# A change to a kernel

A Trainium2 kernel in Tile. Each change is traced through the code before it is run; then its result is given, and at the end why.

## The inputs

The reference program's inputs, by name, type and shape:

~~~text
x: float32 [2708, 512]
adj: float32 [2708, 2708]
L0_gnn_W: float32 [512, 512]
L0_gnn_b: float32 [512]
L2_gnn_W_sa: float32 [512, 512]
L2_gnn_a_sa: float32 [1, 1024]
L2_gnn_W_gcnb: float32 [512, 512]
L2_gnn_b_gcnb: float32 [512]
L2_gnn_Wa: float32 [1, 1024]
L2_gnn_ba: float32 [1]
L2_gnn_Wb: float32 [1, 1024]
L2_gnn_bb: float32 [1]
L3_gnn_weight: float32 [512, 512]
~~~

## The kernel

This version passes the check below. Parts that the changes do not touch are left out, as marked.

~~~python
from contextlib import ExitStack, contextmanager
import concourse.bass as bass
import concourse.tile as tile
from concourse import mybir
from concourse.masks import make_identity
from concourse._compat import with_exitstack
F32 = mybir.dt.float32
F32R = mybir.dt.float32r
BF16 = mybir.dt.bfloat16
F16 = mybir.dt.float16
I32 = mybir.dt.int32
AF = mybir.ActivationFunctionType
ALU = mybir.AluOpType
AX = mybir.AxisListType
PSUM = bass.MemoryType.PSUM
DRAM = bass.MemoryType.DRAM
P = 128
LN_EPS = 1e-5
HEAD_EPS = 1e-12
# ... lines 20 to 23 left out
ROOM = (0, 9, 8, 7, 7, 6, 6, 6, 5, 5, 5, 5, 5, 4, 4, 4, 4, 4, 4, 4, 4, 1)
DIRECT = {1: (0, 1), 2: (0,), 3: (0,), 5: (0,), 8: (0,), 9: (0,),
          13: (0,), 14: (0,), 15: (0,), 16: (0,), 17: (0,)}
GROUPS = (
# ... lines 28 to 51 left out
):
    nc = tc.nc
    N, D = x.shape
# ... lines 55 to 62 left out
    def rows(b: int) -> int:
        return min(P, N - b * P)
# ... lines 65 to 72 left out
    PER_LAYER = NG * NPART
    const = ctx.enter_context(tc.tile_pool(name="const", bufs=1))
# ... lines 75 to 78 left out
    small = ctx.enter_context(tc.tile_pool(name="small", bufs=4))
    ps_mm = ctx.enter_context(tc.tile_pool(name="ps_mm", bufs=6, space=PSUM))
# ... lines 81 to 85 left out
    ident = const.tile([P, P], F32, name="ident")
# ... lines 87 to 93 left out
    neg_half = const.tile([P, 1], F32, name="neg_half")
# ... lines 95 to 103 left out
    row_sum = const.tile([P, NB], F32, name="row_sum")
    row_cnt = const.tile([P, NB], F32, name="row_cnt")
    dinv = const.tile([P, NB], F32, name="dinv")
    head = const.tile([P, NB], F32, name="head")
    rdeg = const.tile([P, NB], F32, name="rdeg")
# ... lines 109 to 129 left out
    def run_layer(layer: int, products, prep, finish):
        base = layer * PER_LAYER
        ready = {}
        acc = {}
        for k in range(PER_LAYER):
# ... lines 135 to 140 left out
            if part == 0:
                acc = {
                    b: [ps_mm.tile([P, D], F32, tag="mm", name=f"l{layer}_{n}_{b}") for n in products]
# ... lines 144 to 164 left out
        ps = ps_sm.tile([P, KC, P], dt, tag="sm", name=f"{name}p{b}")
# ... lines 166 to 172 left out
        ps = ps_mm.tile([P, D], F32, tag="mm", name=f"{name}{b}")
# ... lines 174 to 179 left out
        for b0_ in range(0, NB, KC):
# ... lines 181 to 202 left out
    with tc.tile_pool(name="pre0", bufs=1) as pre:
        w0 = pre.tile([P, KC, D], F32, name="w0")
        weights(w0, w0_t)
        for b in range(NB):
            m = rows(b)
            nc.scalar.dma_start(fb[b][:m], x[b * P : b * P + m, :])
            ar = pre.tile([P, N], F32, tag="arow", name=f"arow{b}", bufs=2)
# ... lines 210 to 213 left out
            nc.vector.tensor_scalar(
                ar[:m], ar[:m], 0.0, 0.0, op0=ALU.is_gt, op1=ALU.add,
                accum_out=row_cnt[:m, b : b + 1],
# ... lines 217 to 223 left out
        nc.vector.tensor_scalar(head, head, HEAD_EPS, None, op0=ALU.max)
        nc.vector.reciprocal(head, head)
        nc.vector.tensor_tensor(rdeg, row_cnt, head, op=ALU.mult)
        nc.vector.tensor_tensor(rdeg, rdeg, row_sum, op=ALU.add)
# ... lines 228 to 237 left out
    with tc.tile_pool(name="l1", bufs=1) as l1:
        head_row = l1.tile([P, N], F32, name="head_row")
# ... lines 240 to 259 left out
    with tc.tile_pool(name="l2", bufs=1) as l2:
        sl_row = l2.tile([P, N], F32, name="sl_row")
        with tc.tile_pool(name="pre2", bufs=1) as pre:
# ... lines 263 to 298 left out
        with tc.tile_pool(name="main2", bufs=2) as main:
# ... lines 300 to 368 left out
    with tc.tile_pool(name="pre3", bufs=1) as pre:
# ... lines 370 to 407 left out
def sparse_layers(ctx, tc, x, adj, adj_t, w0_t, b0, w_sa, a_sa, w_gcnb, b_gcnb, wa, ba, wb, bb, w3_t,
                  out, over):
    nc = tc.nc
    N, D = x.shape
# ... lines 412 to 415 left out
    def rows(b: int) -> int:
        return min(P, N - b * P)
# ... lines 418 to 421 left out
    const = ctx.enter_context(tc.tile_pool(name="s_const", bufs=1))
    feat = ctx.enter_context(tc.tile_pool(name="s_feat", bufs=1))
    small = ctx.enter_context(tc.tile_pool(name="s_small", bufs=4))
# ... lines 425 to 431 left out
    index_of = {
        g[0]: const.tile([P, sum(ROOM[b] for b in g)], I32, tag=f"i{g[0]}", name=f"i{g[0]}")
        for g in GROUPS
    }
    at_of = {b: sum(ROOM[c] for c in g if c < b) for g in GROUPS for b in g}
    index = {
        b: index_of[g[0]][:, at_of[b] : at_of[b] + ROOM[b]] for g in GROUPS for b in g
# ... lines 439 to 443 left out
    ident = const.tile([P, P], F32, name="s_ident")
    make_identity(nc, ident)
# ... lines 446 to 449 left out
    neg_half = const.tile([P, 1], F32, name="s_neg_half")
    nc.vector.memset(neg_half, -0.5)
    row_sum = const.tile([P, NB], F32, name="s_row_sum")
    nc.vector.memset(row_sum, 1.0)
    dinv = const.tile([P, NB], F32, name="s_dinv")
    rdeg = const.tile([P, NB], F32, name="s_rdeg")
# ... lines 456 to 458 left out
    dia_own = const.tile([P, NB], F32, name="s_dia_own")
    nc.vector.memset(dia_own, 0.0)
    dia_pos = const.tile([P, NB], F32, name="s_dia_pos")
    own0 = const.tile([P, NB], F32, name="s_own0")
    own1 = const.tile([P, NB], F32, name="s_own1")
    head0_row = const.tile([P, P], F32, name="s_head0_row")
# ... lines 465 to 477 left out
    def in_order():
# ... lines 479 to 481 left out
        start = next(k for k in reversed(range(len(traced))) if traced[k] is last) + 1
# ... lines 483 to 493 left out
    def rsqrt_of(dst, v, m: int, n: int, name: str):
        r = small.tile([P, 2, 4], F32, tag="rsqs", name=f"rsqs_{name}")
        r0, r1 = r[:m, 0, :n], r[:m, 1, :n]
        nc.scalar.activation(r0, v, AF.Sqrt)
        nc.vector.reciprocal(r0, r0)
# ... lines 499 to 504 left out
        nc.vector.tensor_tensor(dst, r0, r1, op=ALU.mult)
    def layernorm(dst, t, m: int, name: str, on_pool: bool = False, on_act: bool = False):
        st = small.tile([P, 6], F32, tag="st", name=f"st_{name}")
        nc.vector.bn_stats(st[:m], t[:m])
        mv = small.tile([P, 2], F32, tag="mv", name=f"mv_{name}")
        nc.vector.bn_aggr(mv[:m], st[:m])
        rs = small.tile([P, 2], F32, tag="rs", name=f"rs_{name}")
        nc.vector.tensor_scalar(mv[:m, 1:2], mv[:m, 1:2], LN_EPS, None, op0=ALU.add)
        if on_pool:
            nc.gpsimd.tensor_tensor(rs[:m, 0:1], mv[:m, 1:2], neg_half[:m], op=ALU.pow)
        else:
            rsqrt_of(rs[:m, 0:1], mv[:m, 1:2], m, 1, name)
        if on_act:
# ... lines 518 to 520 left out
            return nc.scalar.activation(
                dst, t[:m], AF.Identity, bias=rs[:m, 1:2], scale=rs[:m, 0:1]
            )
        return nc.vector.tensor_scalar(
            dst, t[:m], mv[:m, 0:1], rs[:m, 0:1], op0=ALU.subtract, op1=ALU.mult
        )
    l01_ps = ctx.enter_context(ExitStack())
    ps_mm = l01_ps.enter_context(tc.tile_pool(name="s_ps_mm", bufs=2, reuse_waits="tile", space=PSUM))
    l0_ps = ctx.enter_context(ExitStack())
    ps_t = l0_ps.enter_context(
        tc.tile_pool(name="s_ps_t", bufs=1, side="right", reuse_waits="tile", space=PSUM)
    )
    ps_s = l0_ps.enter_context(
        tc.tile_pool(name="s_ps_s", bufs=1, side="right", reuse_waits="tile", space=PSUM)
    )
    l01 = ctx.enter_context(ExitStack())
    heads = l01.enter_context(tc.tile_pool(name="s_heads", bufs=1, reuse_waits="tile"))
    head_row = heads.tile([P, N], F32, name="s_head_row")
    with tc.tile_pool(name="s_pre", bufs=1) as pre:
        TM = max(ROOM)
        TS = max(sum(ROOM[b] for b in g) for g in GROUPS)
        GM = max(len(g) for g in GROUPS)
        NT = NB + 3
        CUT = (NB // 2) * P
        arows = {}
# ... lines 546 to 548 left out
        def load(b: int):
            m = rows(b)
            arows[b] = []
            for c0, c1 in ((0, CUT), (CUT, N)):
                ar = pre.tile([P, CUT], F32, tag="arow", name=f"arow{b}_{c0}", bufs=4)
                nc.sync.dma_start(ar[:m, : c1 - c0], adj[b * P : b * P + m, c0:c1])
                arows[b].append(ar[:m, : c1 - c0])
        def load_x(b: int):
            m = rows(b)
            nc.sync.dma_start(place_of_x(b)[:m, :D], x[b * P : b * P + m, :])
            nc.sync.dma_start(packed[0][:m, b, :], adj_t[b * P : b * P + m, 0:P])
        arrival = [b for g in GROUPS for b in g] + [0]
        for b in arrival[:2]:
            load(b)
            load_x(b)
# ... lines 564 to 567 left out
        for d in (y_rows, x1_rows, x2_rows, xw_rows):
            z = zero.bitcast(F16)[:, :P] if d is xw_rows else zero
            nc.scalar.dma_start(
                d[PAD:, :D].rearrange("p (k i) -> p k i", i=P),
                z[:, None, :].to_broadcast([P, KC, P]),
# ... lines 573 to 580 left out
        nc.gpsimd.affine_select(
            out=tri, in_=tri, pattern=[[1, P]], compare_op=ALU.is_gt, fill=0.0, base=0,
# ... lines 583 to 585 left out
        nc.gpsimd.affine_select(
            out=step, in_=ident, pattern=[[1, P]], compare_op=ALU.not_equal, fill=-1.0,
            base=-1, channel_multiplier=-1,
        )
        off_dia = pre.tile([P, P], BF16, name="s_off_dia")
        nc.vector.tensor_scalar(off_dia, ident, 0.0, None, op0=ALU.is_equal)
        slot = pre.tile([P, TM * P], mybir.dt.int16, name="s_slot")
        nc.gpsimd.iota(slot, pattern=[[1, TM * P]], base=0, channel_multiplier=0)
        turn_i = pre.tile([P, TM], I32, name="s_turn_i")
        nc.gpsimd.iota(turn_i, pattern=[[P, TM]], base=1, channel_multiplier=1)
        order = pre.tile([P, TM], F32, name="s_order")
        nc.vector.tensor_copy(order, turn_i)
        start_i = pre.tile([P, NB], I32, name="s_start_i")
        nc.gpsimd.iota(start_i, pattern=[[P, NB]], base=-PAD, channel_multiplier=0)
        start = pre.tile([P, NB], F32, name="s_start")
        nc.vector.tensor_copy(start, start_i)
        lane_i = pre.tile([P, GM], I32, name="s_lane_i")
        nc.gpsimd.iota(lane_i, pattern=[[0, GM]], base=0, channel_multiplier=1)
        lane = pre.tile([P, GM], BF16, name="s_lane")
        nc.vector.tensor_copy(lane, lane_i)
        keep = pre.tile([P, GM, NB], BF16, name="s_keep")
        nc.vector.memset(keep, 1.0)
        nc.vector.memset(keep[:, :, 0:1], 0.0)
        def sum_rows(b: int):
            m = rows(b)
            for h, ar in enumerate(arows[b]):
                unused = pre.tile([P, CUT], mybir.dt.uint8, tag="unused", name=f"unused{b}_{h}", bufs=1)
                nc.scalar.activation(
                    unused[:m, : ar.shape[1]], ar, AF.Copy, accum_out=row_sums[:m, b, h : h + 1]
                )
        def degree(b: int):
            m = rows(b)
            deg = small.tile([P, 1], F32, tag="deg", name=f"deg{b}")
# ... lines 619 to 625 stand in the diff
            g = group_of[b]
            i = g.index(b)
            m = rows(b)
            if i == 0:
                find = ps_s.tile([P, D], F32, tag="find", name=f"find{b}", bufs=2)
                n = len(g)
                search[g] = {
                    "hits": find[:, : n * NB].rearrange("p (g s) -> p g s", g=n),
                    "before": find[:, n * NB : n * (NB + 1)],
                    "diff": find[:, D // 2 : D // 2 + n * NT],
                }
            mask = pre.tile([P, NB * P], BF16, tag="mask", name=f"mask{b}", bufs=2)
            nc.vector.memset(mask[:, N:], 0.0)
            for ar, c0 in zip(arows[b], (0, CUT)):
                nc.vector.tensor_scalar(
                    mask[:m, c0 : c0 + ar.shape[1]], ar, 0.0, None, op0=ALU.not_equal
                )
                own = b * P - c0
                if own_by_itself(b) and 0 <= own < ar.shape[1]:
                    nc.vector.scalar_tensor_tensor(
                        mask[:m, b * P : b * P + m], ar[:, own : own + m], 0.0, off_dia[:m, :m],
                        op0=ALU.not_equal, op1=ALU.mult,
                    )
                    scr = small.tile([P, P], F32, tag="dia", name=f"dia{b}", bufs=1)
                    nc.vector.scalar_tensor_tensor(
                        scr[:m, :m], ar[:, own : own + m], 1.0, ident[:m, :m],
                        op0=ALU.mult, op1=ALU.mult, accum_out=dia[:m, b : b + 1],
# ... lines 653 to 659 stand in the diff
                    start=True, stop=True,
                )
        def own_diagonal(b: int):
            if own_by_itself(b):
                g, m = group_of[b], rows(b)
                nc.vector.scalar_tensor_tensor(
                    dia_own[:m, b : b + 1], search[g]["hits"][:m, g.index(b), b : b + 1], 0.0,
                    dia[:m, b : b + 1], op0=ALU.is_equal, op1=ALU.mult,
                )
        def count(g):
            b0_, G = g[0], len(g)
            hit = small.tile([P, GM, NB], BF16, tag="hit", name=f"hit{b0_}")
            nc.vector.tensor_scalar(hit[:, :G], search[g]["hits"], 0.0, None, op0=ALU.is_gt)
            turn = small.tile([P, GM, NB], F32, tag="turn", name=f"turn{b0_}")
            nc.vector.tensor_tensor_scan(
                turn[:, :G].rearrange("p g s -> p (g s)"),
                keep[:, :G].rearrange("p g s -> p (g s)"),
                hit[:, :G].rearrange("p g s -> p (g s)"), 0.0, op0=ALU.mult, op1=ALU.add,
            )
            nc.vector.tensor_copy(found[:, b0_ : b0_ + G], turn[:, :G, NB - 1])
            table = small.tile([P, GM, NT], BF16, tag="table", name=f"table{b0_}")
            nc.vector.tensor_tensor(table[:, :G, :NB], turn[:, :G], hit[:, :G], op=ALU.mult)
            nc.vector.tensor_copy(table[:, :G, NB + 2], lane[:, :G])
            search[g].update(table=table)
        def count_partitions(g):
            b0_, G = g[0], len(g)
            nc.tensor.matmul(
                search[g]["before"], tri, found[:, b0_ : b0_ + G], start=True, stop=True
            )
        def steps_of(g):
            b0_, G = g[0], len(g)
            table, diff = search[g]["table"], search[g]["diff"]
            base = small.tile([P, 2, GM], F32, tag="base", name=f"base{b0_}")
            nc.vector.tensor_copy(base[:, 0, :G], search[g]["before"])
            nc.vector.tensor_scalar(
                base[:, 1, :G], base[:, 0, :G], WHOLE128, WHOLE128, op0=ALU.add, op1=ALU.subtract
            )
            nc.vector.tensor_copy(table[:, :G, NB], base[:, 1, :G])
            nc.vector.tensor_tensor(
                table[:, :G, NB + 1], base[:, 0, :G], base[:, 1, :G], op=ALU.subtract
            )
            nc.tensor.matmul(
                diff, step, table[:, :G].rearrange("p g c -> p (g c)"), start=True, stop=True
            )
            search[g]["base"] = base
        def look_up(g):
            b0_, G = g[0], len(g)
            base, diff = search[g]["base"], search[g]["diff"]
            steps = small.tile([P, GM, NT], BF16, tag="steps", name=f"steps{b0_}")
            nc.scalar.copy(steps[:, :G], diff.rearrange("p (g c) -> p g c", g=G))
# ... lines 710 to 725 stand in the diff
            search[g]["looked"] = lv
        def keep_looked(g):
            T = sum(ROOM[b] for b in g)
            look = pre.tile([P, TS, NT], F32, tag="look", name=f"look{g[0]}", bufs=2)
            nc.scalar.copy(look[:, :T], search[g]["looked"])
            search[g]["look"] = look
        def list_nodes(g):
            b0_ = g[0]
            T = sum(ROOM[b] for b in g)
            look = search.pop(g)["look"]
            own = small.tile([P, TS], F32, tag="turns", name=f"turns{b0_}")
            at = 0
            for b in g:
                nc.vector.tensor_tensor(
                    own[:, at : at + ROOM[b]], order[:, : ROOM[b]],
                    look[:, at : at + ROOM[b], NB], op=ALU.subtract,
                )
                at += ROOM[b]
            nc.vector.tensor_tensor(own[:, :T], own[:, :T], look[:, :T, NB + 1], op=ALU.subtract)
            col = look[:, :T, :NB]
            nc.vector.tensor_tensor(
                col, col, own[:, :T, None].to_broadcast([P, T, NB]), op=ALU.is_equal
            )
            nc.vector.tensor_tensor(
                col, col, start[:, None, :].to_broadcast([P, T, NB]), op=ALU.mult
            )
            nc.vector.tensor_reduce(own[:, :T, None], col, axis=AX.X, op=ALU.add)
            nc.vector.scalar_tensor_tensor(
                index_of[b0_][:, :T], own[:, :T], float(PAD), look[:, :T, NB + 2],
                op0=ALU.add, op1=ALU.add,
            )
            row_at = small.tile([P, TS], I32, tag="row_at", name=f"row_at{b0_}")
            nc.vector.tensor_scalar(
                row_at[:, :T], index_of[b0_][:, :T], N - 1, None, op0=ALU.min
            )
            at = 0
            for b in g:
                m = rows(b)
                for i, j in enumerate(direct(b)):
                    nc.sync.dma_start(
                        packed[b][:, i, :], adj_t[j * P : (j + 1) * P, b * P : b * P + m]
                    )
                for t in range(ROOM[b]):
                    to_fetch.append((b, t, row_at[:, at + t : at + t + 1]))
                at += ROOM[b]
        to_fetch = []
        def fetch(n: int):
            for b, t, row in to_fetch[:n]:
                nc.gpsimd.indirect_dma_start(
                    out=packed[b][:, t + len(direct(b)), :], out_offset=None, in_=adj_t,
                    in_offset=bass.IndirectOffsetOnAxis(ap=row, axis=0), element_offset=b * P,
                )
            del to_fetch[:n]
        sum0 = ps_mm.tile([P, D], F32, tag="sum0", name="l0_0", bufs=1)
        summed = []
        x_t, y_of = {}, {}
        def transpose_x(b: int):
            m = rows(b)
            xr = place_of_x(b)
# ... lines 785 to 790 stand in the diff
        def project0(b: int):
            m = rows(b)
            xt = x_t.pop(b)
            ps = ps_mm.tile([P, D], F32, tag="mm", name=f"y{b}")
            for k in range(KC):
# ... lines 796 to 801 stand in the diff
            y_of[b] = y
        def fold(b: int):
            m = rows(b)
            y, xr = y_of[b], place_of_x(b)
            nc.vector.scalar_tensor_tensor(
                own0[:m, b : b + 1], dia_own[:m, b : b + 1], 1.0, dinv[:m, b : b + 1],
                op0=ALU.add, op1=ALU.mult,
            )
            nc.vector.tensor_tensor(xr[:m, :D], xr[:m, :D], b0_row[:m], op=ALU.add)
            nc.vector.scalar_tensor_tensor(
                xr[:m, :D], y[:m, :D], own0[:m, b : b + 1], xr[:m, :D], op0=ALU.mult, op1=ALU.add
            )
        def grow0(b: int):
            y, m = y_of.pop(b), rows(b)
            nc.tensor.matmul(
                sum0, packed[0][:m, b, :], y[:m, :D], start=(not summed),
# ... lines 818 to 836 stand in the diff
                row_sum[:m, b0_ : b0_ + n], row_sums[:m, b0_ : b0_ + n, 0],
                row_sums[:m, b0_ : b0_ + n, 1], op=ALU.add,
            )
        counts_of = {}
        def count_positive(g, pool, ps):
            b0_, G, m = g[0], len(g), rows(g[0])
            hr = ps.tile([P, D], F32, tag="find" if ps is ps_s else "sum1", name=f"hr{b0_}",
                         bufs=2 if ps is ps_s else 1)
            cnt = hr[:, D - GM :]
            counts_of[g] = hr
            at = slice(b0_, b0_ + G)
            nc.vector.tensor_scalar(
                dia_pos[:m, at], dia_own[:m, at], 0.0, None, op0=ALU.is_gt
            )
            for k, b in enumerate(g):
                n, nd = tiles(b), len(direct(b))
                valid = small.tile([P, TM], BF16, tag="valid", name=f"valid{b}")
                nc.vector.tensor_scalar(valid[:, : ROOM[b]], index[b], PAD, None, op0=ALU.is_lt)
                pos = pool.tile([P, TM + 2, P], BF16, tag="pos", name=f"pos{b}", bufs=1)
                nc.vector.tensor_scalar(pos[:, :n, :m], packed[b], 0.0, None, op0=ALU.is_gt)
                for i in range(n):
                    nc.tensor.matmul(
                        cnt[:m, k : k + 1], pos[:, i, :m],
# ... lines 860 to 952 stand in the diff
        tot = ps_s.tile([P, D], F32, tag="find", name="tot", bufs=2)
        nc.tensor.matmul(tot[0:1, :NB], ones, found, start=True, stop=True)
        n_over = const.tile([1, 1], F32, name="s_n_over")
        nc.vector.tensor_tensor(room, tot[0:1, :NB], room, op=ALU.is_gt)
        nc.vector.tensor_reduce(n_over, room, axis=AX.X, op=ALU.add)
    work = ctx.enter_context(tc.tile_pool(name="s_work", bufs=2, side="right", reuse_waits="tile"))
    w2 = ctx.enter_context(ExitStack())
    wp = w2.enter_context(tc.tile_pool(name="s_w2", bufs=1, side="right", reuse_waits="tile"))
    wsa = wp.tile([P, KC, D], F32, name="s_wsa")
    bw = wp.tile([P, KC, D], BF16, name="s_bw")
    vr_row = wp.tile([P, D], F32, name="s_vr_row")
# ... lines 964 to 967 left out
    sum1 = ps_mm.tile([P, D], F32, tag="sum1", name="l1_0", bufs=1)
    with tc.tile_pool(name="s_l0", bufs=10, reuse_waits="tile") as lp:
        a_row = lp.tile([P, 2, D], F32, tag="a_row", name="s_a_row", bufs=1)
        vec = lp.tile([P, 2, KC], F32, tag="vec", name="s_vec", bufs=1)
# ... lines 972 to 977 left out
        def attention_columns(s: int):
            for k in range(KC):
                scr = lp.tile([P, D], F32, tag="scr", name=f"scr{s}_{k}", bufs=1)
                nc.vector.scalar_tensor_tensor(
                    scr, wsa[:, k, :], 1.0, a_row[:, s, :], op0=ALU.mult, op1=ALU.mult,
                    accum_out=vec[:, s, k : k + 1],
                )
        def attention_rows():
            for s, row in enumerate((vl_row, vr_row)):
                pv = ps_t.tile([P, KC, P], F32, tag="t", name=f"pv{s}")
                for k in range(KC):
                    nc.tensor.transpose(
                        pv[:, k, :], vec[:, s, k : k + 1].to_broadcast([P, P]), ident
                    )
                nc.scalar.copy(row.rearrange("p (k i) -> p k i", i=P), pv)
        def signs(k: int):
            w3 = work.tile([P, D], F32, tag="xb", name=f"s_w3_{k}")
            nc.scalar.dma_start(w3, w3_t[k * P : (k + 1) * P, :])
            neg = lp.tile([P, D], F32, tag="scr", name=f"s_neg{k}", bufs=1)
            nc.vector.tensor_scalar(neg, w3, 0.0, None, op0=ALU.is_lt)
            nc.vector.scalar_tensor_tensor(
                bw[:, k, :], w3, 0.0, neg, op0=ALU.is_gt, op1=ALU.subtract
            )
        nc.vector.memset(own1[:, 0:1], 1.0)
        grown1 = []
        def grow1(j: int):
            r = rows(j)
            inc = lp.tile([P, P], F32, tag="inc0", name=f"inc0_{j}", bufs=2)
            a = packed[0][:r, j, :]
            nc.vector.scalar_tensor_tensor(
                inc[:r], a, 0.0, head0_row[:r], op0=ALU.is_gt, op1=ALU.mult
            )
            nc.vector.tensor_tensor(inc[:r], inc[:r], a, op=ALU.add)
            nc.tensor.matmul(
                sum1, inc[:r], (f[j] if j else first[1])[:r, :D], start=(not grown1),
                stop=(len(grown1) == NB - 1),
            )
            grown1.append(j)
        between = {
            2: [attention_loads], 4: [lambda: attention_columns(0)],
            5: [lambda: attention_columns(1)], 6: [attention_rows],
# ... lines 1019 to 1027 stand in the diff
                src = [
                    gathered(lp, D, y_rows, b, t) for t in range(ROOM[b])
                ]
                dsrc = []
                for i, j in enumerate(direct(b)):
                    if j == b:
                        own = lp.tile([P, D], F32, tag="own", name=f"y_own{b}", bufs=1)
                        nc.sync.dma_start(own[:m], y_rows[b * P : b * P + m, :])
                        dsrc.append(own)
                    else:
                        dsrc.append(first[0])
                src = dsrc + src
                ps = ps_mm.tile([P, D], F32, tag="mm", name=f"l0_{b}")
                for i, moving in enumerate(src):
# ... lines 1042 to 1051 left out
            nc.vector.scalar_tensor_tensor(
                t[:m], ps[:m], dinv[:m, b : b + 1], old[:m, :D], op0=ALU.mult, op1=ALU.add
# ... lines 1054 to 1056 left out
            for step_ in between.get(at, []):
# ... lines 1058 to 1077 left out
    ps_acc = l2_ps.enter_context(
        tc.tile_pool(name="s_ps_acc", bufs=2, side="right", reuse_waits="tile", space=PSUM)
# ... lines 1080 to 1083 left out
    def open_block(b: int, pool, ps_pool, tag: str):
        m = rows(b)
        old, _ = old_new(b)
        own = small.tile([P, 5], F32, tag="own", name=f"own{b}")
        for c, row in enumerate((vl_row, own_row[:, 0, :], own_row[:, 1, :])):
            scr = work.tile([P, D], F32, tag="xb", name=f"scr2_{b}_{c}")
            nc.vector.scalar_tensor_tensor(
                scr[:m], old[:m, :D], 1.0, row[:m], op0=ALU.mult, op1=ALU.mult,
                accum_out=own[:m, c : c + 1],
# ... lines 1093 to 1095 left out
        nc.tensor.transpose(slp[:, :m], own[:m, 0:1].to_broadcast([m, P]), ident[:m, :m])
# ... lines 1097 to 1100 left out
    def weights_of(ev, av, sl, a, scores, name: str):
        n = len(scores)
        for i, score in enumerate(scores):
# ... lines 1104 to 1117 left out
    def finish1(b: int, ps):
# ... lines 1119 to 1121 left out
        nc.scalar.activation(t[:m], old[:m, :D], AF.Copy, scale=own1[:m, b : b + 1])
        nc.vector.scalar_tensor_tensor(
            t[:m], ps[:m], rdeg[:m, b : b + 1], t[:m], op0=ALU.mult, op1=ALU.add
        )
        layernorm(new[:m, :D], t, m, f"1_{b}", on_act=True)
        nc.vector.scalar_tensor_tensor(
            t[:m], new[:m, :D], 1.0, vr_row[:m], op0=ALU.mult, op1=ALU.mult,
            accum_out=new[:m, D : D + 1],
        )
        nc.sync.dma_start(x2_rows[b * P : b * P + m, :], new[:m, :])
    with tc.tile_pool(name="s_l1", bufs=8, reuse_waits="tile") as lp:
        pv = ps_mm.tile([P, D], F32, tag="mm", name="pv2")
        nc.tensor.transpose(pv[:, : 2 * KC], vrows, ident[: 2 * KC, : 2 * KC])
        nc.vector.tensor_copy(wab.rearrange("p t k -> p (t k)"), pv[:, : 2 * KC])
        def grow2(j: int, n: int):
            r = rows(j)
            st = state[0]
            ae = lp.tile([P, 2, P], F32, tag="ae0", name=f"ae0_{j}", bufs=2)
# ... lines 1140 to 1145 left out
            nc.scalar.copy(av, a)
# ... lines 1147 to 1151 left out
        for at, b in enumerate(sequence):
            m = rows(b)
            if b:
                nd = len(direct(b))
                src = [features(b, i, first[1]) for i in range(nd)]
                src += [gathered(lp, D, x1_rows, b, t) for t in range(ROOM[b])]
                ps = ps_mm.tile([P, D], F32, tag="mm", name=f"l1_{b}")
                for i0 in range(0, len(src), 4):
                    n = min(4, len(src) - i0)
                    a = packed[b][:, i0 : i0 + n, :]
                    inc = lp.tile([P, 4, P], F32, tag="inc", name=f"inc{b}_{i0}", bufs=3)
                    iv = inc[:, :n, :m]
                    row = head_row[:, None, b * P : b * P + m].to_broadcast([P, n, m])
                    nc.vector.scalar_tensor_tensor(iv, a, 0.0, row, op0=ALU.is_gt, op1=ALU.mult)
# ... lines 1166 to 1171 left out
            else:
                ps = sum1
# ... lines 1174 to 1176 left out
            if at == 1:
                open_block(0, wp2, ps_mm, "mm")
# ... lines 1179 to 1184 left out
    with tc.tile_pool(name="s_l2o", bufs=1, reuse_waits="tile") as op, \
            tc.tile_pool(name="s_l2", bufs=2, reuse_waits="tile") as lp, \
            tc.tile_pool(name="s_ps_pr", bufs=2, reuse_waits="tile", space=PSUM) as ps_pr, \
            tc.tile_pool(name="s_ps_s2", bufs=2, reuse_waits="tile", space=PSUM) as ps_s2:
        ident_b = op.tile([P, P], BF16, name="s_ident_b")
        nc.vector.tensor_copy(ident_b, ident)
# ... lines 1191 to 1194 left out
        def prepare(b: int, c: int):
# ... lines 1196 to 1199 left out
            if run is None:
                own = st["own"]
                ae = lp.tile([P, 2, P], F32, tag="aeo", name=f"aeo{b}", bufs=2)
# ... lines 1203 to 1210 left out
                nc.vector.scalar_tensor_tensor(
                    own[:m, 4:5], dia_own[:m, b : b + 1], 0.0, own[:m, 3:4],
                    op0=ALU.not_equal, op1=ALU.mult,
                )
                nc.scalar.activation(
                    ae[:m, 0, :m], ident[:m, :m], AF.Copy, scale=dia_own[:m, b : b + 1]
                )
                nc.scalar.activation(ae[:m, 1, :m], ident[:m, :m], AF.Copy, scale=own[:m, 4:5])
# ... lines 1219 to 1271 left out
        def project2(b: int):
# ... lines 1273 to 1275 left out
            pt = op.tile([P, KC, 2, P], F32, tag="pt", name=f"pt2_{b}", bufs=1)
# ... lines 1277 to 1350 left out
        for at, b in enumerate(order2):
# ... lines 1352 to 1375 left out
    with tc.tile_pool(name="s_l3", bufs=13, reuse_waits="tile") as lp, \
            tc.tile_pool(name="s_ps_w", bufs=1, reuse_waits="tile", space=PSUM) as ps_w, \
            tc.tile_pool(name="s_ps_3", bufs=4, reuse_waits="tile", space=PSUM) as ps_3:
# ... lines 1379 to 1507 left out
):
# ... lines 1509 to 1529 left out
    for name, a in given.items():
        a = np.ascontiguousarray(a)
        arrays[f"in_{name}_dram"] = a
        args.append(
            nc.dram_tensor(
# ... lines 1535 to 1537 left out
    args.append(nc.dram_tensor("out_dram", x.shape, F32, kind="ExternalOutput").ap())
# ... lines 1539 to 1542 left out
~~~

## The check

Each version is built for the chip and then run in the instruction-level simulator with its race detector on. The run must end, and the outputs must be finite and agree with the reference within bounds. A version can fail by a data race, a semaphore race, a deadlock, NaN or inf, wrong values, a read of memory that it has not written, or a refusal by the build. The simulator fills memory that was never written with NaN and refuses most reads of bytes that still belong to an earlier tile. Tile gives a tile its slot at its first write; tiles of one tag take their slots in the order in which the code first writes them, while other ready work may be reordered; a deadlock over slots is found when the kernel is built.

## Change 1, to the kernel above

~~~diff
--- before.py
+++ after.py
@@ -619,7 +619,13 @@
             nc.vector.scalar_tensor_tensor(
                 deg[:m], row_sums[:m, b, 0:1], 1.0, row_sums[:m, b, 1:2], op0=ALU.add, op1=ALU.add
             )
-            nc.gpsimd.tensor_tensor(dinv[:m, b : b + 1], deg[:m], neg_half[:m], op=ALU.pow)
+            degree_of[b] = deg
+        degree_of = {}
+        def root(b: int):
+            m = rows(b)
+            nc.gpsimd.tensor_tensor(
+                dinv[:m, b : b + 1], degree_of.pop(b)[:m], neg_half[:m], op=ALU.pow
+            )
         search = {}
         group_of = {b: g for g in GROUPS for b in g}
         def mark(b: int):
@@ -653,7 +659,6 @@
                     )
             for j in direct(b):
                 nc.vector.memset(mask[:m, j * P : (j + 1) * P], 0.0)
-            sum_rows(b)
             for s in range(NB):
                 nc.tensor.matmul(
                     search[g]["hits"][:, i, s : s + 1], mask[:m, s * P : (s + 1) * P], ones_b[:m],
@@ -710,16 +715,16 @@
             looked = ps_s.tile([P, D], F32, tag="looked", name=f"looked{b0_}", bufs=1)
             T = sum(ROOM[b] for b in g)
             lv = looked[:, : T * NT].rearrange("p (t c) -> p t c", t=T)
+            after = pre.tile([P, TS * P], BF16, tag="after", name=f"after{b0_}", bufs=1)
             at = 0
             for i, b in enumerate(g):
-                after = pre.tile([P, TM * P], BF16, tag="after", name=f"after{b}", bufs=2)
                 nc.vector.tensor_scalar(
-                    after[:, : ROOM[b] * P], slot[:, : ROOM[b] * P], base[:, 0, i : i + 1], None,
-                    op0=ALU.is_ge,
-                )
-                for t in range(ROOM[b]):
+                    after[:, at * P : (at + ROOM[b]) * P], slot[:, : ROOM[b] * P],
+                    base[:, 0, i : i + 1], None, op0=ALU.is_ge,
+                )
+                for t in range(at, at + ROOM[b]):
                     nc.tensor.matmul(
-                        lv[:, at + t, :], after[:, t * P : (t + 1) * P], steps[:, i, :],
+                        lv[:, t, :], after[:, t * P : (t + 1) * P], steps[:, i, :],
                         start=True, stop=True,
                     )
                 at += ROOM[b]
@@ -785,6 +790,10 @@
             pt = ps_t.tile([P, KC, P], F32, tag="t", name=f"pt0_{b}")
             for k in range(KC):
                 nc.tensor.transpose(pt[:, k, :m], xr[:m, k * P : (k + 1) * P], ident[:m, :m])
+            x_t[b] = pt
+        def keep_transposed(b: int):
+            m = rows(b)
+            pt = x_t[b]
             xt = pre.tile([P, KC, P], F32, tag="xt", name=f"xt0_{b}", bufs=2)
             nc.scalar.copy(xt[:, :, :m], pt[:, :, :m])
             x_t[b] = xt
@@ -796,6 +805,10 @@
                 nc.tensor.matmul(
                     ps[:m], xt[:, k, :m], w0[:, k, :], start=(k == 0), stop=(k == KC - 1)
                 )
+            y_of[b] = ps
+        def scale0(b: int):
+            m = rows(b)
+            ps = y_of[b]
             y = f[0] if b == 0 else pre.tile([P, D], F32, tag="y", name=f"yt{b}", bufs=3)
             nc.scalar.activation(y[:m, :D], ps[:m], AF.Copy, scale=dinv[:m, b : b + 1])
             nc.scalar.dma_start(y_rows[b * P : b * P + m, :], y[:m, :D])
@@ -818,19 +831,6 @@
                 stop=(len(summed) == NB - 1),
             )
             summed.append(b)
-        def head_of_block0():
-            counts = small.tile([P, 3], F32, tag="counts", name="counts0", bufs=1)
-            add_row_sums((0,))
-            for h, ar in enumerate(arows.pop(0)):
-                nc.vector.tensor_scalar(
-                    ar, ar, 0.0, 0.0, op0=ALU.is_gt, op1=ALU.add, accum_out=counts[:, h : h + 1]
-                )
-            nc.vector.tensor_tensor(counts[:, 2:3], counts[:, 0:1], counts[:, 1:2], op=ALU.add)
-            hd = small.tile([P, 2], F32, tag="hd0", name="hd0", bufs=1)
-            weights_of_ones(hd[:, 0:1], hd[:, 1:2], counts[:, 2:3], 0, 1, P)
-            hr = ps_s.tile([P, D], F32, tag="find", name="hr0", bufs=2)
-            nc.tensor.transpose(hr[:, :P], hd[:, 0:1].to_broadcast([P, P]), ident)
-            nc.scalar.copy(head0_row, hr[:, :P])
         def add_row_sums(g):
             b0_, n, m = g[0], len(g), rows(g[0])
             nc.vector.tensor_tensor(
@@ -860,93 +860,110 @@
                         valid[:, i - nd : i - nd + 1] if i >= nd else ones_b,
                         start=(i == 0), stop=(i == n - 1),
                     )
-        def heads_of(g):
+        def head_steps(g, ps):
             b0_, G, m = g[0], len(g), rows(g[0])
             at = slice(b0_, b0_ + G)
-            hr = counts_of.pop(g)
-            cnt = hr[:, D - GM :]
-            add_row_sums(g)
             hd = small.tile([P, 3, GM], F32, tag="hd", name=f"hd{b0_}")
             h0, h1, cv = (hd[:m, c, :G] for c in range(3))
-            nc.vector.tensor_tensor(cv, cnt[:m, :G], dia_pos[:m, at], op=ALU.add)
-            weights_of_ones(h0, h1, cv, b0_, G, m)
-            nc.vector.tensor_tensor(own1[:m, at], h0, dia_pos[:m, at], op=ALU.mult)
-            nc.vector.tensor_tensor(own1[:m, at], own1[:m, at], dia_own[:m, at], op=ALU.add)
-            nc.vector.tensor_tensor(own1[:m, at], own1[:m, at], rdeg[:m, at], op=ALU.mult)
-            nc.vector.tensor_scalar(own1[:m, at], own1[:m, at], 1.0, None, op0=ALU.add)
-            for k in range(G):
-                nc.tensor.transpose(
-                    hr[:, k * m : (k + 1) * m], hd[:m, 0, k : k + 1].to_broadcast([m, P]),
-                    ident[:m, :m],
-                )
-            nc.scalar.copy(head_row[:, b0_ * P : b0_ * P + G * m], hr[:, : G * m])
-        def weights_of_ones(h0, h1, cv, b0_: int, G: int, m: int):
-            nc.vector.tensor_scalar(h1, cv, HEAD_EPS**2, None, op0=ALU.max)
-            nc.gpsimd.tensor_tensor(h0, h1, neg_half[:m].to_broadcast([m, G]), op=ALU.pow)
-            nc.vector.tensor_tensor(h1, cv, h0, op=ALU.mult)
-            nc.vector.tensor_tensor(h1, h1, row_sum[:m, b0_ : b0_ + G], op=ALU.add)
-            nc.vector.reciprocal(rdeg[:m, b0_ : b0_ + G], h1)
+            def counts():
+                add_row_sums(g)
+                if g == (0,):
+                    nc.vector.tensor_tensor(cv, counts0[:, 0:1], counts0[:, 1:2], op=ALU.add)
+                else:
+                    nc.vector.tensor_tensor(
+                        cv, counts_of[g][:m, D - GM : D - GM + G], dia_pos[:m, at], op=ALU.add
+                    )
+                nc.vector.tensor_scalar(h1, cv, HEAD_EPS**2, None, op0=ALU.max)
+            def roots():
+                nc.gpsimd.tensor_tensor(h0, h1, neg_half[:m].to_broadcast([m, G]), op=ALU.pow)
+            def shares():
+                nc.vector.tensor_tensor(h1, cv, h0, op=ALU.mult)
+                nc.vector.tensor_tensor(h1, h1, row_sum[:m, at], op=ALU.add)
+                nc.vector.reciprocal(rdeg[:m, at], h1)
+                if g == (0,):
+                    counts_of[g] = ps.tile(
+                        [P, D], F32, tag="find" if ps is ps_s else "sum1", name="hr0", bufs=2
+                    )
+                    return
+                nc.vector.tensor_tensor(own1[:m, at], h0, dia_pos[:m, at], op=ALU.mult)
+                nc.vector.tensor_tensor(own1[:m, at], own1[:m, at], dia_own[:m, at], op=ALU.add)
+                nc.vector.tensor_tensor(own1[:m, at], own1[:m, at], rdeg[:m, at], op=ALU.mult)
+                nc.vector.tensor_scalar(own1[:m, at], own1[:m, at], 1.0, None, op0=ALU.add)
+            def spread():
+                hr = counts_of[g]
+                for k in range(G):
+                    nc.tensor.transpose(
+                        hr[:, k * m : (k + 1) * m], hd[:m, 0, k : k + 1].to_broadcast([m, P]),
+                        ident[:m, :m],
+                    )
+            def keep_heads():
+                hr = counts_of.pop(g)
+                dst = head0_row if g == (0,) else head_row[:, b0_ * P : b0_ * P + G * m]
+                nc.scalar.copy(dst, hr[:, : G * m])
+            return [counts, roots, shares, spread, keep_heads]
+        counts0 = small.tile([P, 2], F32, tag="counts", name="counts0", bufs=1)
+        def count_block0():
+            for h, ar in enumerate(arows.pop(0)):
+                nc.vector.tensor_scalar(
+                    ar, ar, 0.0, 0.0, op0=ALU.is_gt, op1=ALU.add, accum_out=counts0[:, h : h + 1]
+                )
         last_at = {g: arrival.index(g[-1]) for g in GROUPS}
         fetched_at = {}
         NTURN = len(arrival)
         def came(at: int):
             return arrival[at] if 0 <= at < NTURN else None
+        def each(action, at: int):
+            if 0 <= at < NTURN:
+                action(arrival[at])
+        steps_left = []
+        late_heads = list(GROUPS)
         def turn(at: int):
             step_of = {at - last_at[g]: g for g in GROUPS}
-            b = came(at - 1)
-            if b is not None:
-                degree(b)
-                if b:
-                    own_diagonal(b)
-            b = came(at)
-            if b:
-                mark(b)
-            elif b == 0:
-                sum_rows(0)
-            b = came(at + 2)
-            if b is not None:
-                load_x(b)
-                load(b)
-            if 3 in step_of:
-                list_nodes(step_of[3])
-            if 2 in step_of:
-                steps_of(step_of[2])
-            if 1 in step_of:
-                count(step_of[1])
-            b = came(at - 2)
-            if b is not None:
-                project0(b)
-            if 1 in step_of:
-                count_partitions(step_of[1])
-            if 2 in step_of:
-                look_up(step_of[2])
-            b = came(at - 1)
-            if b is not None:
-                transpose_x(b)
-            b = came(at - 3)
-            if b is not None:
-                fold(b)
-                grow0(b)
-            if 2 in step_of:
-                keep_looked(step_of[2])
+            def chain(action, since: int):
+                if since in step_of:
+                    action(step_of[since])
+            each(root, at - 2)
+            for e in steps_left:
+                e[0][0] and e[0][0]()
+            each(lambda b: b and mark(b), at)
+            each(sum_rows, at)
+            each(load_x, at + 2)
+            each(load, at + 2)
+            each(transpose_x, at)
+            each(degree, at - 1)
+            each(lambda b: b and own_diagonal(b), at - 1)
+            chain(steps_of, 2)
+            chain(count, 1)
+            each(scale0, at - 2)
+            each(keep_transposed, at)
+            each(project0, at - 1)
+            chain(keep_looked, 3)
+            chain(count_partitions, 1)
+            chain(look_up, 2)
+            each(fold, at - 3)
+            each(grow0, at - 3)
+            for e in steps_left:
+                e.pop(0)[1]()
+            steps_left[:] = [e for e in steps_left if e]
+            chain(list_nodes, 3)
             if to_fetch:
                 fetch(6 if at < NTURN else len(to_fetch))
-                left = {g[0] for g in GROUPS if any(e[0] in g for e in to_fetch)}
+                left = {g for g in GROUPS if any(e[0] in g for e in to_fetch)}
                 for g in GROUPS:
-                    if last_at[g] + 3 <= at and g[0] not in left:
+                    if last_at[g] + 3 <= at and g not in left:
                         fetched_at.setdefault(g, at)
-            for g in GROUPS:
-                since = at - fetched_at.get(g, at)
-                if at < NTURN and since == 2:
-                    count_positive(g, pre, ps_mm)
-                if since == 3 and g in counts_of:
-                    heads_of(g)
+            there = [g for g in late_heads if at - fetched_at.get(g, at) >= 2]
+            if there and not steps_left and at < NTURN:
+                g = there[0]
+                late_heads.remove(g)
+                count_positive(g, pre, ps_mm)
+                counts, roots, shares, spread, keep_ = head_steps(g, ps_mm)
+                steps_left.append([(None, counts), (roots, shares), (spread, keep_)])
             if at == NTURN:
-                head_of_block0()
+                count_block0()
         with in_order():
-            for at in range(NTURN + 3):
+            for at in range(NTURN + 4):
                 turn(at)
-        late_heads = [g for g in GROUPS if NTURN - fetched_at[g] <= 2]
         room = pre.tile([1, NB], F32, name="s_room")
         for b in range(NB):
             nc.vector.memset(room[:, b : b + 1], float(P * ROOM[b]))
@@ -1019,9 +1036,21 @@
             8: [lambda: signs(0)], 10: [lambda: signs(1)], 12: [lambda: signs(2)],
             14: [lambda: signs(3)],
         }
+        def several(*actions):
+            def act():
+                for a in actions:
+                    a()
+            return act
+        counts, roots, *others = head_steps((0,), ps_s)
+        counts()
+        roots()
+        several(*others)()
         for n, g in enumerate(late_heads):
-            between.setdefault(7 + 2 * n, []).append(lambda g=g: count_positive(g, lp, ps_s))
-            between.setdefault(8 + 2 * n, []).append(lambda g=g: heads_of(g))
+            steps_ = head_steps(g, ps_s)
+            between.setdefault(7 + 2 * n, []).append(
+                several(lambda g=g: count_positive(g, lp, ps_s), steps_[0])
+            )
+            between.setdefault(8 + 2 * n, []).append(several(*steps_[1:]))
         for at, b in enumerate(sequence):
             m = rows(b)
             if b:
~~~

### Trace

1. The diff, in order.
 - `degree` stores `deg` (`small`, tag `deg`, 4 slots) in `degree_of`; a new `root(b)` does the GpSimd pow into `dinv`.
 - `sum_rows` leaves `mark` and is called from `turn`.
 - `after` becomes one `[P, TS * P]` BF16 tile per group, 1 slot, indexed from `at`.
 - `transpose_x` splits off `keep_transposed` (PSUM tag `t` to `xt`); `project0` splits off `scale0` (PSUM tag `mm` to `y`).
 - `head_of_block0`, `heads_of` and `weights_of_ones` become `head_steps` (five closures) and `count_block0` with `counts0`.
 - `turn` is reordered; heads run one group at a time through `steps_left`; turns go to NTURN + 3.
 - Block 0's head moves into the `s_l0` section.

2. Sizes. `ROOM` has 22 entries; with one per block, NB is 22. `arrival` is 21 blocks plus 0, so NTURN is 22 and `at` runs 0 to 25. The `[P, KC, P]` transposes filling D columns give KC = 4 and D = 512, one F32 bank. NT = 25.

3. `degree`/`root`. Block at position p: `sum_rows` in turn p, `degree` in p+1, `root` in p+2, `scale0` in p+2 after `root`, `fold` in p+3. At most two `deg` tiles are alive against 4 slots. Position 21 (block 0) gets `root` at 23, `scale0` at 23, `fold` and `grow0` at 24. Each `dinv` column is written before its readers. The pow reads and writes SBUF F32 only, which GpSimd may touch.

4. `sum_rows` and `arow`. There are 4 slots, two halves per block. In turn p, `mark`, then `sum_rows`, then `load_x(p+2)` and `load(p+2)`. Does the load overwrite a half that someone still reads? Readers of block p are `mark` and `sum_rows`, both traced earlier, so the slot wait falls on earlier code. Block 0 is read once more by `count_block0` in turn 22; the last `load` is position 21, in turn 19, so nothing reuses its slots.

5. `own_diagonal(at - 1)` now follows `mark(at)`, which writes other columns of the same `find` bank with `start=True`. Are the older hits lost? The Trainium skill's PSUM page says `first_mm` clears the bits over the bank, not the data; each hit is a single start-stop matmul, so the older column keeps its value. The read and the writes share a bank, and Tile serializes two engines on one bank of a tensor.

6. `after`. For a group with rooms 9 and 8: block one fills columns 0 to 1151, block two 1152 to 2175; matmuls use t = 0..8 and then 9..16, each reading `after[:, t*128:(t+1)*128]` and writing `lv[:, t, :]`. The old form wrote `lv[:, at + t, :]` from local t; the two agree. Columns past T are never read. Space: the old tags held 2 × 9 × 128 × 2 = 4608 bytes. The `looked` bank bounds T × 25 to 512, so T ≤ 20 and the new tile is at most 5120 bytes: 512 bytes of growth at most. The pool total cannot be formed from the printed lines.

7. `looked` has one slot. `look_up(g)` runs in last+2 and `keep_looked(g)` now in last+3. If the next group has one block, its `look_up` falls in that same turn, but `chain(keep_looked, 3)` precedes `chain(look_up, 2)`, so the slot's release stands earlier in the code. `list_nodes` pops `search[g]` in turn last+3 after `keep_looked` set `look`. On `find`, `mark` precedes `steps_of` and `look_up` in both versions, with the same turns.

8. Projection chain. Turn p: transpose into `t` (1 slot), copied out by `keep_transposed` in the same turn. Turn p+1: `keep_transposed(p+1)` writes `xt`, then `project0(p)` reads its own `xt`; 2 slots hold both. `mm`: `scale0(p-1)` precedes `project0(p)`, so two slots suffice. `y_of[p]` is `ps` at p+1, `y` at p+2, popped by `grow0` at p+3; `y` has 3 slots and at most two are alive. At turn 22, `project0` takes block 0; by 24 all chains have ended.

9. `steps_left`. A group started in turn t runs `counts` in t+1, `roots` and `shares` in t+2, `spread` and `keep_` in t+3. The `(None, counts)` pair is guarded by `e[0][0] and`. A new group starts only once the list is empty, so the single `sum1` slot has one owner, with its last read (`keep_`) before the next `count_positive`. The latest start is turn 21, ending in 24, inside the range. `sum1` for `l1_0` comes later.

10. Head arithmetic. `counts` reads `counts_of[g][:m, D - GM : D - GM + G]`, which is the old `cnt[:m, :G]`, with one PSUM operand. `spread` writes `hr` only after `cv` was made. `rdeg`, `own1` and `head_row` get the old expressions in the old order.

11. Block 0. `counts0` lives in `small`, written in turn 22 for both halves, read after `pre` has closed. Is `row_sums` still alive there? Its allocation is left out. The old code ran `add_row_sums` for late heads in this same section: a group whose last block is at position 20 reaches `list_nodes` only in turn 23, so it was late there too, and read `row_sums` after `pre`. That read after `pre` is therefore not new: the version before the change has it and passes. `hd` is `[P, 3, GM]` with m = 128, G = 1; `hr0` takes a `find` slot after `tot`; `head0_row` is written before the loop that calls `grow1`. `own1` column 0 has its memset.

12. Late heads. `late_heads` keeps what was not started. Do the later slots 7+2n and 8+2n exceed the 22 places of `sequence`? That needs n ≥ 7, or at least eight late groups. Rooms sum to 107; at six fetches a turn, groups of about 17 to 20 complete about every three turns, matching the three-turn head pipeline, with the first start near turn 8. About five groups start by turn 20, leaving few. `GROUPS` itself is left out, but no printed line suggests eight late ones. Each lambda binds `g=g`, and `several(*steps_[1:])` binds its closures at once. `hd` tiles are created early but take slots at first write, one after another in code order.

13. Names. `weights_of_ones` and `head_of_block0` have no printed caller left; `degree_of`, `counts0` and `several` are bound before use. The row-index tiles `row_at` keep their timing: `list_nodes` and `fetch` stay in the same turns as before.

14. Weighing. No fault was found. The riskiest new access is block 0's head read after `pre` closes; `counts0 = small.tile(...)` and the already late `add_row_sums` close it. The remaining doubt is the up to 512 bytes in `pre` and the hidden `GROUPS`. The forecast is that the version passes.

Verdict before the run: it passes the check (chance of passing: 86 in 100).

### Result

The version passed the check.

## Why change 1 passed

A near version deadlocked:

~~~text
DeadlockException: Deadlock detected!
Tile pos8_1828 (needed by I-1829, InstTensorScalarPtr from kernel.py::856) is waiting for a slot of tag 'pos' of pool 's_pre' (bufs=1); all of that tag's slots are held by pos7_1818.
Tile arow19_0_1887 (needed by I-1888, InstDMACopy from kernel.py::554) is waiting for a slot of tag 'arow' of pool 's_pre' (bufs=4); all of that tag's slots are held by arow17_0_1655, arow17_1408_1657, arow18_0_1754, arow18_1408_1756.
Tile hr7_1814 (needed by I-1820, InstMatmult from kernel.py::858) is waiting for a slot of tag 'sum1' of pool 's_ps_mm' (bufs=1); all of that tag's slots are held by hr4_1583.
[cut]
~~~

From that version to this one:

~~~diff
--- before.py
+++ after.py
@@ -917,4 +917,5 @@
                 action(arrival[at])
         steps_left = []
+        late_heads = list(GROUPS)
         def turn(at: int):
             step_of = {at - last_at[g]: g for g in GROUPS}
@@ -952,9 +953,11 @@
                     if last_at[g] + 3 <= at and g not in left:
                         fetched_at.setdefault(g, at)
-            for g in GROUPS:
-                if at < NTURN and at - fetched_at.get(g, at) == 2:
-                    count_positive(g, pre, ps_mm)
-                    counts, roots, shares, spread, keep_ = head_steps(g, ps_mm)
-                    steps_left.append([(None, counts), (roots, shares), (spread, keep_)])
+            there = [g for g in late_heads if at - fetched_at.get(g, at) >= 2]
+            if there and not steps_left and at < NTURN:
+                g = there[0]
+                late_heads.remove(g)
+                count_positive(g, pre, ps_mm)
+                counts, roots, shares, spread, keep_ = head_steps(g, ps_mm)
+                steps_left.append([(None, counts), (roots, shares), (spread, keep_)])
             if at == NTURN:
                 count_block0()
@@ -962,5 +965,4 @@
             for at in range(NTURN + 4):
                 turn(at)
-        late_heads = [g for g in GROUPS if NTURN - fetched_at[g] <= 2]
         room = pre.tile([1, NB], F32, name="s_room")
         for b in range(NB):
~~~

The easiest place to break is the single `sum1` slot of `ps_mm` (bufs=1). A group takes it in `count_positive`, at the matmul into `cnt`. It gives it back only after `keep_heads` has copied `hr`, three turns later: `counts` in t+1, `roots` and `shares` in t+2, `spread` and `keep_` in t+3. No second group may write `hr` in between.

`if there and not steps_left and at < NTURN:` keeps this. Earlier in the same turn `e.pop(0)[1]()` runs `keep_` of the last pair and `steps_left[:] = [e for e in steps_left if e]` drops the finished entry, so a next group starts only after the previous `keep_`. A group that is ready early stays in `late_heads`.

The near version started every group whose `at - fetched_at` equalled 2, whatever was still open. Its message shows the result: `hr7_1814`, needed by a matmul, waits for `sum1`, held by `hr4_1583`. As `keep_` of group 4 frees the slot in its third turn, group 7 must have started at most two turns after group 4. `pos8_1828` waits on `pos7_1818`, whose matmuls write `hr7`; the `arow19` load likely waits behind the blocked Vector work.

The rule comes from the check and the message: a slot is taken at first write, in code order. Likely `in_order` stops group 4's later work from overtaking; its body is left out.

On a chip. No chip run of this version is shown, and a pass in the simulator leaves that open.

The trace in hindsight. Step 9 decided it: it names the `not steps_left` gate, the one owner of `sum1`, and the last read before the next start.

Step 12 is false in "groups of about 17 to 20 complete about every three turns, matching the three-turn head pipeline". Groups 4 and 7 came due at most two turns apart, so the gate does real work here and delays group 7. Its "about five groups start by turn 20" is an estimate, as `GROUPS` is left out.

Step 11 on `row_sums` and step 6 on space rested on left-out lines. The pass settles for the build and simulator that the late read of `row_sums` is accepted and that the space suffices, and that the late groups fit the `between` places.

To carry over. When a tile's life is stretched over several turns, compare that life with the shortest spacing between two starts, and look for the condition that holds the next start back when the tag has a single slot.
